# A change to a kernel

A Trainium2 kernel in raw Bass. Each change is traced through the code before it is run; then its result is given, and at the end why.

## The inputs

From the reference program:

~~~python
kernel_name = 'mk_recurrent_d1_jaxref_r8_f075e5'
~~~

The reference program's inputs, by name, type and shape:

~~~text
L0_attn_x: float32 [2, 1024, 128]
L0_attn_W_in: float32 [384, 128]
L0_attn_conv_w: float32 [192, 4]
L0_attn_conv_b: float32 [192]
L0_attn_W_gates: float32 [384, 192]
L0_attn_b_gates: float32 [384]
L0_attn_forget_base: float32 [192]
L0_attn_W_out: float32 [128, 192]
L0_ffn_Wqkv: float32 [6, 128, 3072]
L0_ffn_q_scale: float32 [6, 64]
L0_ffn_k_scale: float32 [6, 64]
L0_ffn_Wo: float32 [6, 1024, 128]
L0_ffn_ln_g: float32 [6, 128]
L0_ffn_ln_b: float32 [6, 128]
L0_ffn_W1: float32 [6, 128, 682]
L0_ffn_b1: float32 [6, 682]
L0_ffn_W2: float32 [6, 341, 128]
L0_ffn_b2: float32 [6, 128]
~~~

## The kernel

This version passes the check below. Parts that the changes do not touch are left out, as marked.

~~~python
import math
from contextlib import ExitStack
from dataclasses import dataclass
import numpy as np
import concourse.bass as bass
from concourse import mybir
F32 = mybir.dt.float32
I32 = mybir.dt.int32
F32R = mybir.dt.float32r
BF16 = mybir.dt.bfloat16
ALU = mybir.AluOpType
ACT = mybir.ActivationFunctionType
AX = mybir.AxisListType
P = 128
B, SEQ, DIM = 2, 1024, 128
TILES = SEQ // P
HIDDEN, CONV_K = 192, 4
HID_LO, HID_HI = P, HIDDEN - P
DEPTH, HEADS, DH, WINDOW = 6, 16, 64, 32
INNER = HEADS * DH
HP = HEADS // 2
FF = int(DIM * 4 * 2 / 3)
FF_CHUNKS = [(c, min(P, FF - c)) for c in range(0, FF, P)]
QK_SCALE = 8.0
MASKED = -1e30
LN_EPS = 1e-5
NORM_FLOOR_SQ = 1e-24
STEPS = DEPTH * TILES
# ... lines 29 to 36 stand in the diff
class Step:
    l: object
    t: int
    @property
    def fixed(self):
        return isinstance(self.l, int)
    @property
    def n(self):
        return self.l * TILES + self.t
    @property
    def tile(self):
        return self.t % TILES
    @property
    def layer(self):
        return self.l + self.t // TILES
    @property
    def first(self):
        return self.fixed and self.n == 0
    @property
    def past_first_layer(self):
        return not self.fixed or self.n >= TILES
    @property
    def last_layer(self):
        return self.fixed and self.l == DEPTH - 1
    def __add__(self, k):
        return Step(self.l, self.t + k)
    def __sub__(self, k):
# ... lines 64 to 87 stand in the diff
    for b in range(B):
        if valid(i - 2):
            order += [("probs", b, f) for f in range(2)]
# ... lines 91 to 93 left out
def pv_order(i):
    order = []
# ... lines 96 to 110 left out
def build(nc, a):
    with ExitStack() as ctx:
        def sb(name, shape, dt=F32):
            return ctx.enter_context(nc.sbuf_tensor(name, shape, dt))
        def sem(name):
            return ctx.enter_context(nc.semaphore(name))
        x = sb("x", [P, B, 1 + SEQ])
        xmid = sb("xmid", [P, B, 1 + SEQ])
        branch = sb("branch", [P, B, SEQ])
        ident = sb("ident", [P, P])
        eps_col = sb("eps_col", [P, 1])
# ... lines 122 to 128 stand in the diff
@dataclass(frozen=True)
class RecurrentTiles:
    w_in: object
    par: object
# ... lines 133 to 138 stand in the diff
            return ctx.enter_context(nc.sbuf_tensor(name, shape, dt))
        def sem(name):
            return ctx.enter_context(nc.semaphore(name))
# ... lines 142 to 158 left out
        with nc.Block() as block:
            @block.sync
            def _(sp):
                xin = a["x"].rearrange("b (t p) d -> p (b t) d", p=P)
                for q in range(X_PARTS):
                    sp.dma_start(xt(q * PART, PART).rearrange('p (t d) -> p t d', d=DIM), xin[:, q * PART:(q + 1) * PART, :]).then_inc(s_x[q], 16)
                sp.dma_start(ident[:, :], a["ident"]).then_inc(s_const, 16)
                sp.dma_start(w.rot[:, :, :], a["rot"]).then_inc(w.consts, 16)
# ... lines 167 to 169 left out
            def _(pool):
                nc.gpsimd.memset(eps_col[:, :], LN_EPS).then_inc(s_set, 1)
                nc.gpsimd.memset(rec.one_col[:, 0:1], 1.0 + 1e-6).then_inc(s_set, 1)
# ... lines 173 to 178 stand in the diff
                    w.split_low(nc.gpsimd, pool, 0, part)
            @block.vector
            def _(dve):
# ... lines 182 to 189 left out
                v.tensor_scalar(ve[:, :], mv[:, :, 1], LN_EPS, None, ALU.add).then_inc(s_ve, 1)
# ... lines 191 to 227 left out
def layer_tiles(nc, ctx, a, xmid):
    def sb(name, shape, dt=F32):
        return ctx.enter_context(nc.sbuf_tensor(name, shape, dt))
    def sem(name):
        return ctx.enter_context(nc.semaphore(name))
# ... lines 233 to 235 left out
    w.w_raw = sb("w_raw", [P, 3 * INNER])
    w.w_hi, w.w_lo = sb("w_hi", [P, 3 * INNER], F32R), sb("w_lo", [P, 3 * INNER], F32R)
    w.qk = per_stream("qk", [P, 2 * INNER])
    w.tokens = w.qk[0][:, :].rearrange("p (t d) -> p t d", d=DIM)
# ... lines 240 to 246 left out
    w.rot = sb("rot", [P, TILES, 4 * DH])
# ... lines 248 to 257 left out
    w.wqkv_in, w.hi_ready, w.lo_ready = [[sem(f"w{n}_{what}") for n in "qkv"] for what in ("loaded", "high", "low")]
# ... lines 259 to 272 left out
        row = a["scales"][bass.ds(l * 4 * DH, 4 * DH)]
# ... lines 274 to 288 left out
        for part in range(3):
# ... lines 290 to 310 left out
def layers(nc, a, x, xmid, branch, ident, w, rec):
    with ExitStack() as ctx:
        def sb(name, shape, dt=F32):
            return ctx.enter_context(nc.sbuf_tensor(name, shape, dt))
        def sem(name):
            return ctx.enter_context(nc.semaphore(name))
        def per_stream(name, shape):
            return [sb(f"{name}{b}", shape) for b in range(B)]
        w_hi, w_lo, wo, w1, w2, ln_gb, b2, b1, rot, scales, centre_w, mean_col, ones, v_own, v_back, qbd, kT, pbd = (
# ... lines 320 to 324 left out
        qk = w.qk
        xsh = per_stream("xsh", [P, P])
        xs_hi, xs_lo = ([sb(f"xs_{n}{b}", [P, P], F32R) for b in range(B)] for n in ("hi", "lo"))
        sq = sb("sq", [P, 2 * INNER])
        ss, rinv = (per_stream(n, [P, 2 * HEADS + B]) for n in ("ss", "rinv"))
        newt, floored, lnv = (sb(n, [P, 2 * HEADS + B]) for n in ("newt", "floored", "log_ss"))
        t2 = sb("t2", [P, 2 * INNER])
        qkr = per_stream("qkr", [P, 2 * INNER])
        v_new = per_stream("v_new", [P, INNER])
# ... lines 334 to 338 left out
        ps_qn = [ctx.enter_context(nc.psum_tensor(f"ps_qn{i}", [P, COLS], F32)) for i in range(2)]
# ... lines 340 to 359 stand in the diff
        VAR = P + B * P
        consts, cleared, centre_ready, lo_ready, wo_in, gb_in, w1_in, w2_in, b2_in = (
            w.consts, w.cleared, w.centre_ready, w.lo_ready, w.wo_in, w.gb_in, w.w1_in, w.w2_in, w.b2_in)
        qn_full, qn_done = [[sem(f"qn_{n}{i}") for i in range(2)] for n in ("filled", "evacuated")]
        tr_full, tr_done = [[sem(f"tr_{n}{i}") for i in range(2)] for n in ("filled", "evacuated")]
        pv_full, pv_done = [[sem(f"pv_{n}{i}") for i in range(2)] for n in ("filled", "evacuated")]
        def streams(name):
            return [sem(f"{name}{b}") for b in range(B)]
        tab_ready, mask_in, mask_ready, fx_in = sem("tab_ready"), sem("mask_loaded"), sem("mask_ready"), sem("fx_shifted")
        x_shifted, xs_high, xs_ready = map(streams, ("x_shifted", "xs_high", "xs_ready"))
        squared, ss_sum, newton, logged, rooted, added, qk_ready = map(streams, (
            "squared", "ss_sum", "newton", "logged", "rooted", "added", "qk_ready"))
        v_carried, v_moved, k_carried = map(streams, ("v_carried", "v_moved", "k_carried"))
        s_full, s_read = sem("scores_filled"), sem("scores_read")
        max_ready, exp_ready, sum_ready, rec_ready, probs_ready = map(streams, (
            "max_ready", "exp_ready", "sum_ready", "rec_ready", "probs_ready"))
# ... lines 376 to 383 stand in the diff
        def after_first(eng, semaphore, value, step):
            if not step.first:
                eng.wait_ge(semaphore, value)
        def wait_fill(eng, sems, order, i, what):
            if exists(order, i, what):
                bank, n = fill(order, i, what)
                eng.wait_ge(sems[bank], n)
# ... lines 391 to 409 left out
        with nc.Block() as block:
            @block.sync
            def _(sp):
# ... lines 413 to 448 left out
                def load_weights(i, b):
# ... lines 450 to 465 left out
                    elif (i.t, b) == (3, 1):
                        wait_fill(sp, qn_full, qn_order, i, ("up", 2))
                        w.load_w1(sp, l)
                        wait_fill(sp, qn_done, qn_order, i, ("up", 2))
# ... lines 470 to 475 left out
                def load_recurrent(i, b):
# ... lines 477 to 490 stand in the diff
                def half(i, b):
# ... lines 492 to 494 left out
                    shift_x(*next_tile(i, b))
# ... lines 496 to 501 stand in the diff
                steps(sp, half)
            @block.tensor
            def _(pe):
                mm, tr = nc.tensor.matmul, nc.tensor.transpose
                def flat(t):
                    return t[:, :, :].rearrange("p b t -> p (b t)")
                def next_bank(i, what):
                    bank, n = fill(qn_order, i, what)
                    ring_free(pe, qn_done, bank, n)
                    return bank
                def qkv(i, b, chunks):
# ... lines 513 to 517 left out
                    for c in chunks:
                        bank = next_bank(i, ("qkv", b, c))
                        part = slice(c * COLS, (c + 1) * COLS)
# ... lines 521 to 631 left out
                def ffn_centre(i):
# ... lines 633 to 637 left out
                    mm(ps_qn[bank][:, 0:B * P], centre_w[:, :], flat(fx), start=True, stop=True).then_inc(qn_full[bank], 1)
                def ffn_up(i, c):
# ... lines 640 to 646 left out
                    bank = next_bank(i, ("up", c))
# ... lines 648 to 709 stand in the diff
                    probs_v(i, b, 1)
# ... lines 711 to 713 left out
                    qkv(i, b, (3,))
# ... lines 715 to 726 stand in the diff
                        qkv(i, b, (4,))
                        ffn_broadcast(i)
# ... lines 729 to 736 stand in the diff
                steps(pe, half)
            @block.scalar
            def _(act):
# ... lines 740 to 749 left out
                def evac_probs(i, b, k):
# ... lines 751 to 758 left out
                    for u in range(2):
                        rows = slice(DH * u, DH * (u + 1))
# ... lines 761 to 835 left out
                def ffn_gelu(i, c):
# ... lines 837 to 840 left out
                    act.wait_ge(qn_full[bank], k)
# ... lines 842 to 844 left out
                    f(hid[0:w, c, :, :].rearrange("p b t -> p (b t)"), ps_qn[bank][0:w, B * P:2 * B * P], ACT.Gelu,
                      bias=b1[0:w, len(FF_CHUNKS) + c:len(FF_CHUNKS) + c + 1], scale=1.0).then_inc(gel_ready, 1)
                def rec_bank(i, what):
# ... lines 848 to 940 stand in the diff
                    wait_fill(act, qn_full, qn_order, Step(l - 1, TILES - 1), ("qkv", 1, 2 * part + 1))
                    w.split_high(round_weights, act, l, part)
                def half(i, b):
                    new_layer = i.t == TILES - 1 and b == 1 and not i.last_layer
                    inverse_root(*norm_tile(i, b), i - 3)
                    evac_probs(i, b, 0)
# ... lines 947 to 953 stand in the diff
                    square(i, b, 2)
                    exps(*softmax_tile(i, b))
# ... lines 956 to 989 stand in the diff
                def rotate(i, b, c):
                    if not valid(i):
                        return
                    k, part = c // 2, slice(c * COLS, (c + 1) * COLS)
                    bank, n = fill(qn_order, i, ("qkv", b, c))
                    if c % 2 == 0:
                        if b:
                            dve.wait_ge(added[0], 2 * i.n + k + 1)
                        elif not i.first:
                            dve.wait_ge(added[1], 2 * i.n + k - 1)
# ... lines 1000 to 1102 left out
                def decay_rates():
                    n = 0
                    fb, tmp = rec.par[:, :, 7:8], soft_tmp
                    def link(ins):
                        nonlocal n
                        n += 1
                        ins.then_inc(softplus, 1)
                        dve.wait_ge(softplus, n)
                    dve.wait_ge(rec_par_in, 16)
                    link(v.tensor_scalar(tmp[0][:, :, :], fb, -1.0, None, ALU.mult))
                    link(v.tensor_tensor(tmp[0][:, :, :], tmp[0][:, :, :], fb, ALU.max))
                    link(v.tensor_scalar(rec.half_b[:, :, :], rec.par[:, :, 5:7], 0.5, None, ALU.mult))
                    dve.wait_ge(softplus_exp, 1)
                    e = tmp[1]
                    link(v.tensor_scalar(tmp[2][:, :, :], e[:, :, :], 2.0, None, ALU.add))
                    link(v.reciprocal(tmp[3][:, :, :], tmp[2][:, :, :]))
                    link(v.tensor_tensor(tmp[3][:, :, :], tmp[3][:, :, :], e[:, :, :], ALU.mult))
                    link(v.tensor_tensor(tmp[4][:, :, :], tmp[3][:, :, :], tmp[3][:, :, :], ALU.mult))
                    link(v.tensor_scalar(tmp[5][:, :, :], tmp[4][:, :, :], 1.0 / 17, 1.0 / 15, ALU.mult, ALU.add))
                    for k in (13, 11, 9, 7, 5, 3, 1):
                        link(v.tensor_tensor(tmp[5][:, :, :], tmp[5][:, :, :], tmp[4][:, :, :], ALU.mult))
                        link(v.tensor_scalar(tmp[5][:, :, :], tmp[5][:, :, :], 1.0 / k, None, ALU.add))
                    link(v.tensor_tensor(tmp[5][:, :, :], tmp[5][:, :, :], tmp[3][:, :, :], ALU.mult))
                    link(v.tensor_scalar(tmp[6][:, :, :], fb, 0.0, None, ALU.max))
                    link(v.tensor_scalar(tmp[5][:, :, :], tmp[5][:, :, :], 2.0, None, ALU.mult))
# ... lines 1128 to 1177 stand in the diff
                    less_max(*soft)
                    for c in range(4):
# ... lines 1180 to 1185 stand in the diff
                        evac_v(i, b, 4)
                        evac_v(i, b, 5)
                    else:
# ... lines 1189 to 1191 left out
                        square_sums(i, b)
# ... lines 1193 to 1201 stand in the diff
            @block.gpsimd
            def _(pool):
                g = nc.gpsimd
                def tables(i):
                    if not valid(i):
                        return
                    if not i.first:
                        for c in (2, 3):
                            wait_fill(pool, qn_done, qn_order, i - 1, ("qkv", 1, c))
# ... lines 1211 to 1214 left out
                def floor(s, b, n):
                    lo, hi = root_span(s, b, n)
# ... lines 1217 to 1272 left out
                def spread_roots(i):
# ... lines 1274 to 1279 left out
                    g.tensor_tensor(diag[:, :, :], ident[:, :].unsqueeze(1).broadcast_to([P, B, P]),
                                    rinv[0][:, 2 * HEADS:].unsqueeze(2).broadcast_to([P, B, P]),
                                    ALU.mult).then_inc(diag_ready, 1)
                def low_x(t, b):
                    if not valid(t):
                        return
# ... lines 1286 to 1304 stand in the diff
                    newton_step(s, other, i - 3)
                    scale(s, other, 1)
                    scale(s, other, 0)
# ... lines 1308 to 1320 left out
                        tables(i + 1)
# ... lines 1322 to 1328 stand in the diff
                g.tensor_copy(mask_bf[:, :, :], fc[:, :, :]).then_inc(mask_ready, 1)
                g.tensor_copy(sel_bf[:, :], fsq[:, 0, :]).then_inc(mask_ready, 1)
                tables(Step(0, 0))
                low_x(Step(0, 0), 0)
                steps(pool, half)
def combine(nc, a, x, branch, ident, w):
    with ExitStack() as ctx:
        def sem(name):
            return ctx.enter_context(nc.semaphore(name))
# ... lines 1338 to 1345 left out
        def quarter(t, q, lead=0):
# ... lines 1347 to 1386 left out
    half = np.arange(0, DH, 2, dtype=f)
# ... lines 1388 to 1392 left out
    scale = np.power(base[None, :], power[:, None]).astype(f)
# ... lines 1394 to 1412 left out
        for row in range(WINDOW):
            spread[:, odd, row, odd, :, row] = 1.0
    return m.reshape(P, 2, P), spread.reshape(P, P)
def kernel(L0_attn_x, L0_attn_W_in, L0_attn_conv_w, L0_attn_conv_b, L0_attn_W_gates, L0_attn_b_gates,
# ... lines 1417 to 1424 left out
    rec_par = np.stack([by_channel[0:HID_LO], np.concatenate([by_channel[HID_LO:], by_channel[HID_LO:]])], 1)
# ... lines 1426 to 1430 left out
    b1 = np.asarray(L0_ffn_b1)
    for c, (r, m) in enumerate(FF_CHUNKS):
        small[:, 0:m, SM_VAL + c] = b1[:, r:r + m]
# ... lines 1434 to 1440 stand in the diff
        "x": arr(L0_attn_x), "w_in_t": arr(np.asarray(L0_attn_W_in).T), "w_gates_t": arr(w_gates_t),
        "w_out_t": arr(np.asarray(L0_attn_W_out).T), "rec_par": arr(rec_par), "Wqkv": arr(L0_ffn_Wqkv), "Wo": arr(L0_ffn_Wo),
# ... lines 1443 to 1449 stand in the diff
    r = run_bass_kernel_spmd(nc, [{f"in_{n}": v for n, v in arrays.items()}], core_ids=[0])
    return r.results[0]["out"]
~~~

## The check

Each version is built for the chip and then run in the instruction-level simulator with its race detector on. The run must end, and the outputs must be finite and agree with the reference within bounds. A version can fail by a data race, a semaphore race, a deadlock, NaN or inf, wrong values, a read of memory that it has not written, or a refusal by the build. The simulator fills memory that was never written with NaN and refuses most reads of bytes that still belong to an earlier tile.

## Change 1, to the kernel above

~~~diff
--- before.py
+++ after.py
@@ -29,8 +29,7 @@
 LOOP = 6
 DRAIN = 5
 COLS = 512
-REC_TILES = 4
-TOK = SEQ // REC_TILES
+REC_START = 42
 SM_G, SM_B, SM_B2, SM_VAL, SM_GATE = 0, 1, 2, 3, 6
 SMALL = 9
 @dataclass(frozen=True)
@@ -64,24 +63,26 @@
         return Step(self.l, self.t - k)
 def valid(step):
     return not step.fixed or 0 <= step.n < STEPS
+HIDDEN_AT, CONV_AT, RATES_AT, SCAN_AT, GATE_AT, OUT_AT = 0, 1, 3, 4, 5, 6
 def rec_tile(i, b, stage):
-    half = 2 * (i.n - STEPS) + b - stage
-    return half // 2 if half % 2 == 0 and 0 <= half // 2 < REC_TILES else None
-HIDDEN_AT, GATES_AT, SCAN_AT, OUT_AT = range(4)
-def rec_fills(i, b, stage, names):
+    half = 2 * (i.n - REC_START) + b - stage
+    return half // 2 if half % 2 == 0 and 0 <= half // 2 < TILES else None
+def rec_step(k, stage):
+    return Step(0, REC_START + k + stage // 2)
+def rec_fills(i, b, stage, *names):
     k = rec_tile(i, b, stage)
-    return [] if k is None else [(name, k, n) for name in names for n in range(2)]
+    return [] if k is None else [(name, k) for name in names]
 def qn_order(i):
     order = []
     for b in range(B):
         new = valid(i)
         up = b == 1 and valid(i - 4)
-        order += rec_fills(i, b, HIDDEN_AT, ["hidden"]) + rec_fills(i, b, GATES_AT, ["gate"])
         order += [("qkv", b, c) for c in range(4)] * new
         order += ["centre"] * (b == 0 and valid(i - 3))
+        order += rec_fills(i, b, HIDDEN_AT, "hidden") + rec_fills(i, b, OUT_AT, "branch")
+        order += rec_fills(i, b, GATE_AT, "gate") + rec_fills(i, b, RATES_AT, "decay", "admit")
         order += [("up", 0), ("up", 1)] * up + [("qkv", b, 4)] * new + [("up", 2)] * up
         order += [("qkv", b, 5)] * new
-        order += rec_fills(i, b, GATES_AT, ["rates", "rates_hi"]) + rec_fills(i, b, OUT_AT, ["branch"])
     return order
 def tr_order(i):
     order = []
@@ -122,7 +123,8 @@
         s_const = sem("const_loaded")
         w = layer_tiles(nc, ctx, a, xmid)
         rec = RecurrentTiles(sb("rec_w_in", [P, 2 * HIDDEN]), sb("rec_par", [P, 2, 8]), sb("rec_half_b", [P, 2, 2]),
-                             sb("rec_c4", [P, 2, 1]), sb("rec_one", [P, 2]))
+                             sb("rec_c4", [P, 2, 1]), sb("rec_one", [P, 2]), sb("rec_w_rates", [P, 7 * P]), sb("rec_w_out", [P, 3, P]),
+                             sb("rec_hidden", [P, 3, CONV_K - 1 + P]))
         normalise(nc, a, x, xmid, ident, eps_col, s_const, w, rec)
         layers(nc, a, x, xmid, branch, ident, w, rec)
         combine(nc, a, x, branch, ident, w)
@@ -133,6 +135,9 @@
     half_b: object
     c4: object
     one_col: object
+    w_rates: object
+    w_out: object
+    hidden: object
 def normalise(nc, a, x, xmid, ident, eps_col, s_const, w, rec):
     with ExitStack() as ctx:
         def sb(name, shape, dt=F32):
@@ -173,6 +178,8 @@
                 nc.gpsimd.memset(rec.one_col[:, 1:2], -math.log(2.0)).then_inc(s_set, 1)
                 nc.gpsimd.memset(x[:, :, 0:1], 0.0).then_inc(s_set, 1)
                 w.clear(nc.gpsimd)
+                nc.gpsimd.memset(rec.w_out[:, :, :], 0.0)
+                nc.gpsimd.memset(rec.hidden[:, :, :], 0.0)
                 pool.wait_ge(s_const, 16)
                 for part in range(3):
                     w.split_high(nc.gpsimd.tensor_copy, pool, 0, part)
@@ -340,20 +347,15 @@
         ps_tr = [ctx.enter_context(nc.psum_tensor(f"ps_tr{i}", [P, COLS], F32)) for i in range(2)]
         ps_s = ctx.enter_context(nc.psum_tensor("ps_s", [P, HP, 2, 2 * WINDOW], F32))
         ps_pv = [ctx.enter_context(nc.psum_tensor(f"ps_pv{i}", [P, COLS], F32)) for i in range(2)]
-        late = rot[:, :, :].rearrange("p t d -> p (t d)")
-        gate = w.w_raw[:, :].rearrange("p (g t) -> p g t", g=3)
-        GATE_COLS = 2 * P + B * P
-        wg_lo, wg_hi = late[:, 0:GATE_COLS], late[:, GATE_COLS:2 * GATE_COLS]
-        wo_lo, wo_hi = late[:, 2 * GATE_COLS:2 * GATE_COLS + DIM], late[:, 2 * GATE_COLS + DIM:2 * GATE_COLS + 2 * DIM]
-        def groups(flat, at, width=TOK):
-            return flat[:, at:at + 3 * width].rearrange("p (g t) -> p g t", g=3)
-        LEAD = CONV_K - 1
+        w_low, w_high = rec.w_rates[:, 0:4 * P], rec.w_rates[:, 4 * P:7 * P]
+        LEAD, HIDDEN_COLS = CONV_K - 1, CONV_K - 1 + P
+        def rec_buffer(n):
+            return w.w_raw[:, n * 3 * P:(n + 1) * 3 * P].rearrange("p (g t) -> p g t", g=3)
         soft_tmp = [sb(f"softplus{i}", [P, 2, 1]) for i in range(7)]
-        hidden = [groups(t, 3 * TOK, LEAD + TOK) for t in (t2, qk[1])]
-        conv, decay, admit, drive = groups(qk[1], 0), groups(t2, 0), groups(sq, 0), groups(sq, 3 * TOK)
-        state = [groups(t, 0) for t in v_new]
+        hidden, conv, drive = rec.hidden, [rec_buffer(0), rec_buffer(1)], [rec_buffer(2), rec_buffer(3)]
+        decay, admit, gate = rec_buffer(4), rec_buffer(5), rec_buffer(6)
         def token_tile(k):
-            return slice(k * TOK, (k + 1) * TOK)
+            return slice(k * P, (k + 1) * P)
         def stream_rows(b):
             return slice(HID_HI * b, HID_HI * (b + 1))
         DOWN = slice(P, P + B * P)
@@ -376,8 +378,8 @@
         diag_ready, fxn_ready, gel_ready = map(sem, ("diag_ready", "fxn_ready", "gelu_ready"))
         branch_in, rec_w, rec_wg, rec_par_in = sem("xn_copied"), sem("rec_w_loaded"), sem("rec_gate_w_loaded"), sem("rec_par_loaded")
         softplus, softplus_exp = sem("softplus"), sem("softplus_exp")
-        rec_clear, rec_conv, rec_alpha, rec_var, rec_log, rec_beta, rec_admit, rec_drive, rec_h, rec_gate = map(sem, (
-            "rec_clear", "rec_conv", "rec_alpha", "rec_var", "rec_log", "rec_beta", "rec_admit", "rec_drive", "rec_h", "rec_gate"))
+        rec_conv, rec_alpha, rec_var, rec_log, rec_beta, rec_admit, rec_drive, rec_h, rec_gate = map(sem, (
+            "rec_conv", "rec_alpha", "rec_var", "rec_log", "rec_beta", "rec_admit", "rec_drive", "rec_h", "rec_gate"))
         NEWTON = 5
         def cols(step, lead):
             return slice(step.tile * P + lead, step.tile * P + lead + P)
@@ -477,14 +479,11 @@
                     if (i.n, b) == (1, 0):
                         sp.dma_start(branch[:, :, :], x[:, :, 1:]).then_inc(branch_in, 16)
                         sp.dma_start(rec.w_in[:, :], a["w_in_t"]).then_inc(rec_w, 16)
-                        sp.dma_start(rec.par[:, :, :], a["rec_par"]).then_inc(rec_par_in, 16)
-                    if (i.n, b) == (STEPS - 1, 1):
-                        sp.wait_ge(tab_ready, STEPS)
-                        sp.dma_start(wg_lo, a["w_gates_t"][0:HID_LO, :]).then_inc(rec_wg, 16)
-                        sp.dma_start(wo_lo, a["w_out_t"][0:HID_LO, :]).then_inc(rec_wg, 16)
+                        sp.dma_start(w_low, a["w_gates_t"][0:HID_LO, :]).then_inc(rec_wg, 16)
+                        sp.dma_start(rec.w_out[:, 0, :], a["w_out_t"][0:HID_LO, :]).then_inc(rec_wg, 16)
                         for s in range(B):
-                            sp.dma_start(wg_hi[stream_rows(s), :], a["w_gates_t"][HID_LO:HIDDEN, :]).then_inc(rec_wg, 16)
-                            sp.dma_start(wo_hi[stream_rows(s), :], a["w_out_t"][HID_LO:HIDDEN, :]).then_inc(rec_wg, 16)
+                            sp.dma_start(w_high[stream_rows(s), :], a["w_gates_t"][HID_LO:HIDDEN, s * P:(s + 3) * P]).then_inc(rec_wg, 16)
+                            sp.dma_start(rec.w_out[stream_rows(s), 1 + s, :], a["w_out_t"][HID_LO:HIDDEN, :]).then_inc(rec_wg, 16)
                     if (i.n, b) == (STEPS, 1):
                         sp.wait_ge(qk_ready[0], 2 * STEPS)
                         sp.dma_start(w.tokens[:, :, :], a["x"].rearrange("b (t p) d -> p (b t) d", p=P)).then_inc(w.tokens_in, 16)
@@ -496,6 +495,7 @@
                     carry_k(i, b)
                     move_v(i, b)
                     load_weights(i, b)
+                sp.dma_start(rec.par[:, :, :], a["rec_par"]).then_inc(rec_par_in, 16)
                 sp.dma_start(fc[:, :, :], a["mask"]).then_inc(mask_in, 16)
                 sp.dma_start(fsq[:, 0, :], a["sel"]).then_inc(mask_in, 16)
                 shift_x(Step(0, 0), 0)
@@ -648,62 +648,64 @@
                     mm(ps_qn[bank][0:w, 0:B * P], w1[:, r:r + w], flat(fxn), start=True, stop=True)
                     mm(ps_qn[bank][0:w, B * P:2 * B * P], w1[:, FF + r:FF + r + w], flat(fxn),
                        start=True, stop=True).then_inc(qn_full[bank], 1)
-                def rec_from_x(i, b, what, stage, c0):
-                    k = rec_tile(i, b, stage)
+                def rec_hidden(i, b):
+                    k = rec_tile(i, b, HIDDEN_AT)
                     if k is None:
                         return
-                    if (what, k) == ("hidden", 0):
+                    if k == 0:
                         pe.wait_ge(rec_w, 16)
                         pe.wait_ge(branch_in, 16)
-                    bank = next_bank(i, (what, k, 0))
-                    mm(ps_qn[bank][:, :].rearrange("p (b t) -> p b t", b=B), rec.w_in[:, c0:c0 + HID_LO], branch[:, :, token_tile(k)],
-                       start=True, stop=True).then_inc(qn_full[bank], 1)
-                    bank = next_bank(i, (what, k, 1))
+                    lead = LEAD if k else 0
+                    tokens = slice(k * P - lead, (k + 1) * P)
+                    bank = next_bank(i, ("hidden", k))
+                    out = ps_qn[bank][:, 0:3 * HIDDEN_COLS].rearrange("p (g t) -> p g t", g=3)[:, :, LEAD - lead:]
+                    mm(out[:, 0:B, :], rec.w_in[:, HIDDEN:HIDDEN + HID_LO], branch[:, :, tokens], start=True, stop=True)
                     for s in range(B):
-                        last = mm(ps_qn[bank][stream_rows(s), 0:TOK], rec.w_in[:, c0 + HID_LO:c0 + HIDDEN], branch[:, s, token_tile(k)],
-                                  start=True, stop=True)
+                        last = mm(out[stream_rows(s), 2, :], rec.w_in[:, HIDDEN + HID_LO:2 * HIDDEN], branch[:, s, tokens], start=True, stop=True)
                     last.then_inc(qn_full[bank], 1)
-                def rec_low(out, weights, tile, s):
-                    mm(out, weights, tile[:, s, :], start=True, stop=False)
-                def rec_high(out, weights, tile, s):
-                    return mm(out, weights[stream_rows(s), :], tile[stream_rows(s), 2, :], start=False, stop=True)
+                def rec_gate_projection(i, b):
+                    k = rec_tile(i, b, GATE_AT)
+                    if k is None:
+                        return
+                    bank = next_bank(i, ("gate", k))
+                    out = ps_qn[bank][:, 0:3 * P].rearrange("p (g t) -> p g t", g=3)
+                    mm(out[:, 0:B, :], rec.w_in[:, 0:HID_LO], branch[:, :, token_tile(k)], start=True, stop=True)
+                    for s in range(B):
+                        last = mm(out[stream_rows(s), 2, :], rec.w_in[:, HID_LO:HIDDEN], branch[:, s, token_tile(k)], start=True, stop=True)
+                    last.then_inc(qn_full[bank], 1)
                 def rec_rates(i, b):
-                    k = rec_tile(i, b, GATES_AT)
+                    k = rec_tile(i, b, RATES_AT)
                     if k is None:
                         return
                     if k == 0:
                         pe.wait_ge(rec_wg, 6 * 16)
                     pe.wait_ge(rec_conv, 2 * CONV_K * (k + 1))
-                    banks = [next_bank(i, ("rates", k, s)) for s in range(B)]
-                    for what in range(2):
-                        part, c = slice(what * TOK, (what + 1) * TOK), slice(what * P, (what + 1) * P)
+                    y, banks = conv[k % 2], [next_bank(i, (what, k)) for what in ("decay", "admit")]
+                    out = [ps_qn[bank][:, 0:3 * P].rearrange("p (g t) -> p g t", g=3) for bank in banks]
+                    for n in range(2):
+                        mm(out[n][:, 0:B, :], w_low[:, (n + 1) * P:(n + 2) * P], y[:, 0:B, :], start=True, stop=False)
+                    for turn in range(2):
                         for s in range(B):
-                            rec_low(ps_qn[banks[s]][:, part], wg_lo[:, c], conv, s)
-                        for s in range(B):
-                            last = rec_high(ps_qn[banks[s]][:, part], wg_hi[:, c], conv, s)
-                            if what == 1:
-                                last.then_inc(qn_full[banks[s]], 1)
-                    banks = [next_bank(i, ("rates_hi", k, s)) for s in range(B)]
-                    cs = [slice((2 + s) * P, (3 + s) * P) for s in range(B)]
+                            n, rows = (s + turn) % 2, stream_rows(s)
+                            mm(out[n][:, s, :], w_high[rows, (n + 1 - s) * P:(n + 2 - s) * P], y[rows, 2, :], start=False, stop=(turn == 1))
                     for s in range(B):
-                        rec_low(ps_qn[banks[s]][:, 0:TOK], wg_lo[:, cs[s]], conv, s)
+                        mm(out[s][:, 2, :], w_low[:, 3 * s * P:(3 * s + 1) * P], y[:, s, :], start=True, stop=False)
                     for s in range(B):
-                        rec_high(ps_qn[banks[s]][:, 0:TOK], wg_hi[:, cs[s]], conv, s).then_inc(qn_full[banks[s]], 1)
+                        rows = stream_rows(s)
+                        mm(out[s][:, 2, :], w_high[rows, 2 * s * P:(2 * s + 1) * P], y[rows, 2, :], start=False, stop=True).then_inc(qn_full[banks[s]], 1)
                 def rec_output(i, b):
                     k = rec_tile(i, b, OUT_AT)
                     if k is None:
                         return
                     pe.wait_ge(rec_gate, k + 1)
-                    tile = gate[:, :, token_tile(k)]
-                    banks = [next_bank(i, ("branch", k, s)) for s in range(B)]
+                    bank = next_bank(i, ("branch", k))
+                    out = ps_qn[bank][:, 0:B * P].rearrange("p (s t) -> p s t", s=B)
+                    mm(out, rec.w_out[:, 0, :], gate[:, 0:B, :], start=True, stop=False)
                     for s in range(B):
-                        rec_low(ps_qn[banks[s]][:, 0:TOK], wo_lo, tile, s)
-                    for s in range(B):
-                        rec_high(ps_qn[banks[s]][:, 0:TOK], wo_hi, tile, s).then_inc(qn_full[banks[s]], 1)
+                        last = mm(out[:, s, :], rec.w_out[:, 1 + s, :], gate[:, 2, :], start=False, stop=(s == B - 1))
+                    last.then_inc(qn_full[bank], 1)
                 def half(i, b):
                     transpose_probs(i, b)
-                    rec_from_x(i, b, "hidden", HIDDEN_AT, HIDDEN)
-                    rec_from_x(i, b, "gate", GATES_AT, 0)
                     qkv(i, b, (0, 1))
                     probs_v(i, b, 0)
                     mask(i, b)
@@ -715,12 +717,16 @@
                     if b == 0:
                         ffn_centre(i)
                         transpose_qk(i, b, 1)
+                        rec_hidden(i, b)
                         out_projection(i, b)
+                        rec_output(i, b)
                         transpose_qk(i, b, 0)
                         qkv(i, b, (4,))
                     else:
                         out_projection(i, b)
+                        rec_gate_projection(i, b)
                         transpose_qk(i, b, 1)
+                        rec_rates(i, b)
                         ffn_up(i, 0)
                         ffn_up(i, 1)
                         transpose_qk(i, b, 0)
@@ -729,8 +735,6 @@
                         ffn_up(i, 2)
                     qkv(i, b, (5,))
                     scores(i, b)
-                    rec_rates(i, b)
-                    rec_output(i, b)
                 pe.wait_ge(cleared, 1)
                 pe.wait_ge(centre_ready, 1)
                 pe.wait_ge(mask_ready, 2)
@@ -848,93 +852,79 @@
                     bank, n = fill(qn_order, i, what)
                     act.wait_ge(qn_full[bank], n)
                     return bank
-                def both_streams(bank):
-                    return ps_qn[bank][:, :].rearrange("p (b t) -> p b t", b=B)
+                def rec_groups(bank, width=P):
+                    return ps_qn[bank][:, 0:3 * width].rearrange("p (g t) -> p g t", g=3)
+                def rec_softplus():
+                    act.wait_ge(softplus, 2)
+                    f(soft_tmp[1][:, :, :], soft_tmp[0][:, :, :], ACT.Exp, scale=-1.0).then_inc(softplus_exp, 1)
                 def rec_hidden(i, b):
                     k = rec_tile(i, b, HIDDEN_AT)
                     if k is None:
                         return
-                    tile, old = hidden[k % 2], hidden[(k - 1) % 2]
-                    if k == 0:
-                        act.wait_ge(rec_clear, 1)
-                        act.wait_ge(added[1], 2 * STEPS)
-                    else:
-                        if k == 1:
-                            act.wait_ge(qk_ready[1], 2 * STEPS)
-                        else:
-                            act.wait_ge(rec_conv, 2 * CONV_K * (k - 1))
-                        for n in range(2):
-                            wait_fill(act, qn_done, qn_order, i - 1, ("hidden", k - 1, n))
-                        f(tile[:, :, 0:LEAD], old[:, :, TOK:TOK + LEAD], ACT.Copy)
-                    bank = rec_bank(i, ("hidden", k, 0))
-                    f(tile[:, 0:B, LEAD:], both_streams(bank), ACT.Copy).then_inc(qn_done[bank], 1)
-                    bank = rec_bank(i, ("hidden", k, 1))
-                    f(tile[:, 2, LEAD:], ps_qn[bank][:, 0:TOK], ACT.Copy).then_inc(qn_done[bank], 1)
+                    if k > 0:
+                        act.wait_ge(rec_conv, 2 * CONV_K * k)
+                    lead = LEAD if k else 0
+                    bank = rec_bank(i, ("hidden", k))
+                    f(hidden[:, :, LEAD - lead:], rec_groups(bank, HIDDEN_COLS)[:, :, LEAD - lead:], ACT.Copy).then_inc(qn_done[bank], 1)
                 def rec_gelu(i, b):
-                    k = rec_tile(i, b, GATES_AT)
+                    k = rec_tile(i, b, GATE_AT)
                     if k is None:
                         return
-                    if k == 0:
-                        act.wait_ge(lo_ready[2], DEPTH)
-                    bank = rec_bank(i, ("gate", k, 0))
-                    f(gate[:, 0:B, token_tile(k)], both_streams(bank), ACT.Gelu).then_inc(qn_done[bank], 1)
-                    bank = rec_bank(i, ("gate", k, 1))
-                    f(gate[:, 2, token_tile(k)], ps_qn[bank][:, 0:TOK], ACT.Gelu).then_inc(qn_done[bank], 1)
+                    if k > 0:
+                        wait_fill(act, qn_full, qn_order, rec_step(k - 1, OUT_AT), ("branch", k - 1))
+                    bank = rec_bank(i, ("gate", k))
+                    f(gate, rec_groups(bank), ACT.Gelu).then_inc(qn_done[bank], 1)
                 def rec_tanh(i, b):
-                    k = rec_tile(i, b, GATES_AT)
+                    k = rec_tile(i, b, RATES_AT)
                     if k is None:
                         return
                     if k == 0:
                         act.wait_ge(softplus, 3)
-                        act.wait_ge(ss_sum[1], STEPS)
                     else:
                         act.wait_ge(rec_h, 3 * k)
-                    for s in range(B):
-                        bank = rec_bank(i, ("rates", k, s))
-                        f(decay[:, s, :], ps_qn[bank][:, 0:TOK], ACT.Tanh, bias=rec.half_b[:, 0, 0:1], scale=0.5)
-                        f(admit[:, s, :], ps_qn[bank][:, TOK:2 * TOK], ACT.Tanh, bias=rec.half_b[:, 0, 1:2],
-                          scale=0.5).then_inc(qn_done[bank], 1)
-                    for s in range(B):
-                        bank = rec_bank(i, ("rates_hi", k, s))
-                        mine, other = stream_rows(s), stream_rows(1 - s)
-                        f(decay[mine, 2, :], ps_qn[bank][mine, 0:TOK], ACT.Tanh, bias=rec.half_b[mine, 1, 0:1], scale=0.5)
-                        f(admit[mine, 2, :], ps_qn[bank][other, 0:TOK], ACT.Tanh, bias=rec.half_b[other, 1, 1:2],
-                          scale=0.5).then_inc(qn_done[bank], 1)
+                    bank = rec_bank(i, ("decay", k))
+                    lo, hi = stream_rows(0), stream_rows(1)
+                    z = rec_groups(bank)
+                    f(decay[:, 0:B, :], z[:, 0:B, :], ACT.Tanh, bias=rec.half_b[:, 0, 0:1], scale=0.5)
+                    f(decay[lo, 2, :], z[lo, 2, :], ACT.Tanh, bias=rec.half_b[lo, 1, 0:1], scale=0.5)
+                    f(admit[lo, 2, :], z[hi, 2, :], ACT.Tanh, bias=rec.half_b[hi, 1, 1:2], scale=0.5).then_inc(qn_done[bank], 1)
+                    bank = rec_bank(i, ("admit", k))
+                    z = rec_groups(bank)
+                    f(admit[:, 0:B, :], z[:, 0:B, :], ACT.Tanh, bias=rec.half_b[:, 0, 1:2], scale=0.5)
+                    f(decay[hi, 2, :], z[hi, 2, :], ACT.Tanh, bias=rec.half_b[hi, 1, 0:1], scale=0.5)
+                    f(admit[hi, 2, :], z[lo, 2, :], ACT.Tanh, bias=rec.half_b[lo, 1, 1:2], scale=0.5).then_inc(qn_done[bank], 1)
                 def rec_decay(i, b):
-                    k = rec_tile(i, b, GATES_AT)
+                    k = rec_tile(i, b, SCAN_AT)
                     if k is None:
                         return
                     if k == 0:
                         act.wait_ge(softplus, 27)
-                    for s in range(B):
-                        wait_fill(act, qn_done, qn_order, i, ("rates", k, s))
-                    f(decay[:, 0:B, :], decay[:, 0:B, :], ACT.Exp, bias=rec.c4[:, 0, :], scale=rec.c4[:, 0, :]).then_inc(rec_alpha, 1)
-                    for s in range(B):
-                        wait_fill(act, qn_done, qn_order, i, ("rates_hi", k, s))
-                    f(decay[:, 2, :], decay[:, 2, :], ACT.Exp, bias=rec.c4[:, 1, :], scale=rec.c4[:, 1, :]).then_inc(rec_alpha, 1)
-                def rec_softplus(i, b):
-                    if rec_tile(i, b, HIDDEN_AT) == 0:
-                        act.wait_ge(softplus, 2)
-                        f(soft_tmp[1][:, :, :], soft_tmp[0][:, :, :], ACT.Exp, scale=-1.0).then_inc(softplus_exp, 1)
+                    for what in ("decay", "admit"):
+                        wait_fill(act, qn_done, qn_order, rec_step(k, RATES_AT), (what, k))
+                    for pg, rows in ((0, slice(0, B)), (1, slice(B, 3))):
+                        f(decay[:, rows, :], decay[:, rows, :], ACT.Exp, bias=rec.c4[:, pg, :], scale=rec.c4[:, pg, :]).then_inc(rec_alpha, 1)
+                    if k >= 2:
+                        act.wait_ge(rec_gate, k - 1)
+                    act.wait_ge(rec_alpha, 2 * (k + 1))
+                    f(drive[k % 2], decay, ACT.Square).then_inc(rec_var, 1)
+                def rec_beta_log(i, b):
+                    k = rec_tile(i, b, SCAN_AT)
+                    if k is None:
+                        return
+                    act.wait_ge(rec_var, k + 1)
+                    f(drive[k % 2], drive[k % 2], ACT.Ln, bias=rec.one_col[:, 0:1], scale=-1.0).then_inc(rec_log, 1)
                 def rec_beta_half(i, b):
                     k = rec_tile(i, b, SCAN_AT)
                     if k is None:
                         return
-                    act.wait_ge(rec_alpha, 2 * (k + 1))
-                    if k > 0:
-                        act.wait_ge(rec_h, 3 * k)
-                    f(drive, decay, ACT.Square).then_inc(rec_var, 1)
-                    act.wait_ge(rec_var, k + 1)
-                    f(drive, drive, ACT.Ln, bias=rec.one_col[:, 0:1], scale=-1.0).then_inc(rec_log, 1)
                     act.wait_ge(rec_log, k + 1)
-                    f(drive, drive, ACT.Exp, bias=rec.one_col[:, 1:2], scale=0.5).then_inc(rec_beta, 1)
+                    f(drive[k % 2], drive[k % 2], ACT.Exp, bias=rec.one_col[:, 1:2], scale=0.5).then_inc(rec_beta, 1)
                 def rec_output(i, b):
                     k = rec_tile(i, b, OUT_AT)
                     if k is None:
                         return
-                    for s in range(B):
-                        bank = rec_bank(i, ("branch", k, s))
-                        f(branch[:, s, token_tile(k)], ps_qn[bank][:, 0:TOK], ACT.Copy).then_inc(qn_done[bank], 1)
+                    bank = rec_bank(i, ("branch", k))
+                    f(branch[:, :, token_tile(k)], rec_groups(bank)[:, 0:B, :], ACT.Copy).then_inc(qn_done[bank], 1)
                 def round_weights(out, weights):
                     return f(out, weights, ACT.Copy)
                 def split_high(l, part):
@@ -947,7 +937,6 @@
                     square(i, b, 0)
                     evac_probs(i, b, 1)
                     square(i, b, 1)
-                    rec_hidden(i, b)
                     evac_pv(i, b)
                     if i.t == 0 and b == 0 and i.past_first_layer:
                         split_high(i.layer, 2)
@@ -956,34 +945,35 @@
                     square(i, b, 3)
                     if b == 0:
                         ffn_square(i)
-                    rec_softplus(i, b)
-                    rec_beta_half(i, b)
                     if b == 1 and valid(i - 4):
                         nc.scalar.preload_act_table(ACT.Gelu)
                     rec_gelu(i, b)
                     evac_k(i, b)
+                    rec_tanh(i, b)
                     if b == 1:
                         ffn_gelu(i, 0)
                         ffn_gelu(i, 1)
                     round_x(*next_tile(i, b))
+                    rec_decay(i, b)
+                    rec_hidden(i, b)
+                    rec_beta_log(i, b)
+                    rec_output(i, b)
+                    rec_beta_half(i, b)
                     if new_layer:
                         split_high(i.layer + 1, 0)
                     evac_q(i, b)
                     if b == 1:
                         ffn_gelu(i, 2)
-                    rec_tanh(i, b)
                     if b == 1 and valid(i - 4):
                         nc.scalar.preload_act_table_set("natural_log_exp_and_others")
                     if new_layer:
                         split_high(i.layer + 1, 1)
-                    rec_decay(i, b)
-                    rec_output(i, b)
                 act.wait_ge(cleared, 1)
                 round_x(Step(0, 0), 0)
                 nc.scalar.preload_act_table_set("natural_log_exp_and_others")
+                rec_softplus()
                 steps(act, half)
-                for s in range(B):
-                    wait_fill(act, qn_done, qn_order, Step(DEPTH - 1, TILES + DRAIN - 1), ("branch", REC_TILES - 1, s))
+                wait_fill(act, qn_done, qn_order, rec_step(TILES - 1, OUT_AT), ("branch", TILES - 1))
             @block.vector
             def _(dve):
                 v = nc.vector
@@ -1128,50 +1118,39 @@
                     link(v.tensor_tensor(tmp[6][:, :, :], tmp[6][:, :, :], tmp[5][:, :, :], ALU.add))
                     link(v.tensor_scalar(rec.c4[:, :, :], tmp[6][:, :, :], -4.0, None, ALU.mult))
                 def rec_conv1d(i, b):
-                    k = rec_tile(i, b, HIDDEN_AT)
+                    k = rec_tile(i, b, CONV_AT)
                     if k is None:
                         return
                     if k == 0:
-                        decay_rates()
-                        dve.wait_ge(qk_ready[1], 2 * STEPS)
-                    else:
-                        dve.wait_ge(rec_admit, k)
-                    for n in range(2):
-                        wait_fill(dve, qn_done, qn_order, i, ("hidden", k, n))
+                        dve.wait_ge(lo_ready[2], DEPTH)
+                    if k >= 2:
+                        dve.wait_ge(rec_admit, k - 1)
+                    wait_fill(dve, qn_done, qn_order, rec_step(k, HIDDEN_AT), ("hidden", k))
                     for c in range(CONV_K):
                         for pg, rows in ((0, slice(0, B)), (1, slice(B, 3))):
-                            src, y = hidden[k % 2][:, rows, c:c + TOK], conv[:, rows, :]
+                            src, y = hidden[:, rows, c:c + P], conv[k % 2][:, rows, :]
                             if c == 0:
                                 v.tensor_scalar(y, src, rec.par[:, pg, 0:1], rec.par[:, pg, 4:5], ALU.mult, ALU.add).then_inc(rec_conv, 1)
                             else:
                                 dve.wait_ge(rec_conv, 2 * CONV_K * k + 2 * (c - 1) + pg + 1)
                                 v.scalar_tensor_tensor(y, src, rec.par[:, pg, c:c + 1], y, ALU.mult, ALU.add).then_inc(rec_conv, 1)
-                def rec_admit_conv(i, b):
-                    k = rec_tile(i, b, GATES_AT)
-                    if k is None:
-                        return
-                    for name in ("rates", "rates_hi"):
-                        for s in range(B):
-                            wait_fill(dve, qn_done, qn_order, i, (name, k, s))
-                    v.scalar_tensor_tensor(admit, admit, 1.0, conv, ALU.add, ALU.mult).then_inc(rec_admit, 1)
                 def rec_scan(i, b):
                     k = rec_tile(i, b, SCAN_AT)
                     if k is None:
                         return
+                    for what in ("decay", "admit"):
+                        wait_fill(dve, qn_done, qn_order, rec_step(k, RATES_AT), (what, k))
+                    v.scalar_tensor_tensor(admit, admit, 1.0, conv[k % 2], ALU.add, ALU.mult).then_inc(rec_admit, 1)
                     dve.wait_ge(rec_admit, k + 1)
                     dve.wait_ge(rec_beta, k + 1)
-                    v.tensor_tensor(drive, drive, admit, ALU.mult).then_inc(rec_drive, 1)
+                    h = drive[k % 2]
+                    v.tensor_tensor(h, h, admit, ALU.mult).then_inc(rec_drive, 1)
                     dve.wait_ge(rec_drive, k + 1)
-                    if k < B:
-                        dve.wait_ge(v_moved[k], STEPS * 32)
-                        dve.wait_ge(v_carried[k], STEPS * 16)
-                    else:
-                        dve.wait_ge(rec_gate, k - 1)
                     if k > 0:
                         dve.wait_ge(rec_h, 3 * k)
                     for c in range(3):
-                        first = 0.0 if k == 0 else state[(k - 1) % 2][:, c, TOK - 1:TOK]
-                        v.tensor_tensor_scan(state[k % 2][:, c, :], decay[:, c, :], drive[:, c, :], first, ALU.mult, ALU.add).then_inc(rec_h, 1)
+                        first = 0.0 if k == 0 else drive[(k - 1) % 2][:, c, P - 1:P]
+                        v.tensor_tensor_scan(h[:, c, :], decay[:, c, :], h[:, c, :], first, ALU.mult, ALU.add).then_inc(rec_h, 1)
                 def half(i, b):
                     soft = softmax_tile(i, b)
                     maxima(*soft)
@@ -1180,6 +1159,7 @@
                         rotate(i, b, c)
                     row_sums(*soft)
                     row_recips(*soft)
+                    rec_conv1d(i, b)
                     if b == 0:
                         square_sums(i, b)
                         take_out0(i)
@@ -1193,9 +1173,8 @@
                         ffn_gate(i, 2)
                         evac_v(i, b, 5)
                         take_out1(i)
-                    rec_conv1d(i, b)
-                    rec_admit_conv(i, b)
                     rec_scan(i, b)
+                decay_rates()
                 dve.wait_ge(consts, 16)
                 steps(dve, half)
                 wait_fill(dve, pv_done, pv_order, Step(DEPTH - 1, TILES + DRAIN - 1), ("out", 0))
@@ -1286,19 +1265,13 @@
                     pool.wait_ge(xs_high[b], t.n + 1)
                     g.tensor_tensor(xs_lo[b][:, :], xsh[b][:, :], xs_hi[b][:, :].bitcast(F32),
                                     ALU.subtract).then_inc(xs_ready[b], 1)
-                def rec_clear_lead(i, b):
-                    if (i.n, b) == (STEPS - 1, 1):
-                        pool.wait_ge(added[1], 2 * STEPS)
-                        g.memset(hidden[0][:, :, 0:LEAD], 0.0).then_inc(rec_clear, 1)
                 def rec_gated(i, b):
-                    k = rec_tile(i, b, SCAN_AT)
+                    k = rec_tile(i, b, GATE_AT)
                     if k is None:
                         return
-                    for n in range(2):
-                        wait_fill(pool, qn_done, qn_order, i - 1, ("gate", k, n))
+                    wait_fill(pool, qn_done, qn_order, i, ("gate", k))
                     pool.wait_ge(rec_h, 3 * (k + 1))
-                    part = gate[:, :, token_tile(k)]
-                    g.tensor_tensor(part, part, state[k % 2], ALU.mult).then_inc(rec_gate, 1)
+                    g.tensor_tensor(gate, gate, drive[k % 2], ALU.mult).then_inc(rec_gate, 1)
                 def half(i, b):
                     s, other = norm_tile(i, b)
                     new_layer = i.t == TILES - 1 and b == 1 and not i.last_layer
@@ -1322,7 +1295,6 @@
                     floor(i, b, i - 3)
                     if new_layer:
                         w.split_low(g, pool, i.layer + 1, 1)
-                    rec_clear_lead(i, b)
                     rec_gated(i, b)
                 pool.wait_ge(consts, 16)
                 pool.wait_ge(mask_in, 2 * 16)
@@ -1434,7 +1406,7 @@
         small[:, 0:m, SM_GATE + c] = b1[:, FF + r:FF + r + m]
     gates_t = np.asarray(L0_attn_W_gates).T
     forget, admit = gates_t[:, 0:HIDDEN], gates_t[:, HIDDEN:]
-    w_gates_t = np.concatenate([forget[:, 0:HID_LO], admit[:, 0:HID_LO], forget[:, HID_LO:], admit[:, HID_LO:],
+    w_gates_t = np.concatenate([forget[:, HID_LO:], admit[:, HID_LO:], forget[:, 0:HID_LO], admit[:, 0:HID_LO],
                                 admit[:, HID_LO:], forget[:, HID_LO:]], 1)
     mask, sel = mask_constants()
     arrays = {
@@ -1443,7 +1415,7 @@
         "W1": arr(L0_ffn_W1), "W2": arr(L0_ffn_W2), "scales": arr(scales), "small": small,
         "rot": rotary_constants(), "mask": mask, "sel": sel, "no_keys": np.zeros((P, HP, WINDOW), np.float32), "ident": np.eye(P, dtype=np.float32),
     }
-    nc = bacc.Bacc("TRN2", target_bir_lowering=False, num_devices=1)
+    nc = bacc.Bacc("TRN2", target_bir_lowering=False, num_devices=1, dynamic_dma_scratch_size=1024)
     aps = {n: nc.dram_tensor(f"in_{n}", v.shape, F32, kind="ExternalInput").ap() for n, v in arrays.items()}
     aps["out"] = nc.dram_tensor("out", (B, SEQ, DIM), F32, kind="ExternalOutput").ap()
     build(nc, aps)
~~~

### Trace

1. The diff, hunk by hunk.
 - `REC_START = 42` replaces `REC_TILES` and `TOK`.
 - Stages become hidden 0, conv 1, rates 3, scan 4, gate 5, out 6. `qn_order` gets single-bank fills.
 - New SBUF: `rec_w_rates`, `rec_w_out`, `rec_hidden`. Two Pool memsets are added.
 - Work buffers move into `w_raw`. `rec_clear` goes.
 - The weight DMAs move to step 1, and `rec_par` goes first on SP.
 - PE, ACT, DVE and Pool recurrent functions are rewritten and re-placed.
 - The gate weight column order changes. The DMA scratch becomes 1024.

2. Stage times. Tile k has hidden at (42+k, b=0), conv at (42+k, 1), rates at (43+k, 1), scan at (44+k, 0), gate at (44+k, 1), out at (45+k, 0). For k=7 the output is at step 52, and the last step is `Step(DEPTH - 1, TILES + DRAIN - 1)`, n = 40+12 = 52. All tiles fit. `rec_step` gives 42+k+stage//2, the same step numbers.

3. Does the PE issue match `qn_order`? For b=0 the order is qkv0-3, centre, hidden, branch, qkv4, qkv5. PE emits centre, `rec_hidden`, `rec_output`, qkv4, qkv5. For b=1 the order is gate, decay, admit, up0, up1, qkv4, up2, qkv5, and PE emits gate projection, rates, ups. They agree. `fill` itself is left out, so its treatment of steps 42 to 47 cannot be checked; it already handles orders that vary in the drain.

4. Space and shapes. New bytes per partition are 3584 + 1536 + 1572 = 6692, while the scratch argument falls to 1024. The full total cannot be formed. Buffers in `w_raw`: 7*384 = 2688 of 3072 columns. The hidden bank uses 3*131 = 393 of 512 columns, with N = 262 moving columns. Legal.

5. Are `w_raw` bytes free? The first writer is conv at (42, 1), behind `dve.wait_ge(lo_ready[2], DEPTH)`. The old code let gelu write all of `w_raw` after that same count, which marks the last split of the last layer. Pool's earlier splits precede it on its queue. ACT's first write there (tanh 0) follows rates, which follow `rec_conv`. Ordered.

6. Hidden tile. At k=0, lead=0: columns 3..130 are written and columns 0..2 hold the memset zeros. At k=1, tokens 125..255 fill all 131 columns. ACT waits `rec_conv >= 8k`, so conv k-1 has finished reading the single buffer. Could `branch` tokens of tile k-1 already be outputs? Output k-1 is written at step 44+k, while hidden k is read at 42+k and evacuated by ACT itself. Gate k reads at 44+k and output k follows through `rec_gate`. No overlap.

7. The two memsets carry no increment. The DMA to `w_out` and the readers of `hidden` are in the next `nc.Block()`, and later Pool work in the same block is waited on. The block's closing code is not printed, but this kernel passes tensors such as `x` between blocks on it.

8. Weight columns. The new order is block 0 = (forget high, admit high), 1 = forget low, 2 = admit low, 3 = (admit high, forget high). `w_high` for s=0 holds blocks 0-2, for s=1 blocks 1-3. For n=1, s=1 the index n+1-s = 1 gives block 2, admit low. Group 2, s=1: `w_low[:, 3P:4P]` and `w_high` index 2 both give block 3. The tanh reads take forget from lo rows of bank 0 and from hi rows of bank 1, and admit from the opposite rows with matching bias rows. Correct. The DMA count is 1+1+4 = 6, matching `6 * 16`.

9. Written bits in `rec_rates`. `start=True` on groups 0 and 1, then two `start=False` adds per bank. Only afterwards does group 2 issue `start=True`, which clears bits for the bank while groups 0 and 1 are complete. Its add follows at once. In `rec_output` one start covers 256 columns and both adds land there; `w_out`'s unused halves are zero. Sums are right.

10. Row tiles. The turns issue (rows 0-63, bank 0), (64-127, bank 1), (0-63, bank 1), (64-127, bank 0). The second and third are different row tiles into one bank, back to back. The Trainium skill's PSUM page says such writes may collide when they run at once. The TensorE page says matmuls end in issue order but may overlap across row groups. This stays a real risk on silicon; whether the checker models overlap inside PE's queue is not shown.

11. Conv double buffer. Conv k≥2 waits `rec_admit >= k-1`, so admit k-2 is done, and that followed PE's rates k-2. The admit instruction reads conv k on the same DVE: PE waited `rec_conv >= 8(k+1)`, ACT waited PE, DVE waits `qn_done`. Ordered by that chain.

12. Decay, admit, drive. Tanh k waits `rec_h >= 3k`, so scan k-1 is done with both. Square k into `drive[k%2]` waits `rec_gate >= k-1`, so Pool has read state k-2; scan k-1's initial column is covered by the tanh wait. The scan is in place element by element, and its inputs start in one quadrant. Gate k is written after the branch k-1 fill completes, so PE has read it.

13. Deadlock. b=0: qkv4 needs the hidden bank; ACT reaches `rec_hidden` after `evac_k` and before `evac_q`, and PE issues transpose 1 before them. `rec_output` needs the centre bank, whose evacuation lines are left out. The SBUF tensors `fc` and `fsq` suggest an early copy. b=1: admit needs gate's bank, freed by `rec_gelu`, which precedes `evac_k`; up0 and up1 need tanh, placed before `ffn_gelu`. `rec_gated` k needs `rec_h` from the previous half. DVE's scan needs beta, which ACT produces before anything that depends on later DVE work. No cycle in the printed lines.

14. Softplus start. DVE waits `rec_par_in`, a DMA now before the loops. ACT waits softplus 2 after `round_x`, which needs only the SP shift and clearing. DVE's link count is 3+5+14+5 = 27, matching the wait of 27. Deleted waits on `qk_ready`, `added`, `v_moved` and `tab_ready` belonged to reused buffers that are no longer touched.

15. Weighing. The chains close in the printed lines. What remains is the adjacent row-tile pair, the unseen `fill` and the centre evacuation. The riskiest new access is conv's write into `w_raw` while the layers still run, closed by `dve.wait_ge(lo_ready[2], DEPTH)`. The forecast is a pass, with a bank conflict as the likeliest failure.

Verdict before the run: it passes the check (chance of passing: 72 in 100).

### Result

The version failed with a data race.

~~~text
PsumBankConflict: PSUM bank conflict (core 0): PE WRITE(ps_qn1) and the earlier PE WRITE(ps_qn1) both use PSUM bank 1, partitions 0-31, and nothing orders them: the earlier instruction is PE instruction #10410 and engine PE is only synchronized with PE instructions through #10390. PSUM collision: two Tensor Engine matmuls from different row tiles (stationary operands at SBUF partitions 64 and 0, tiling mode 64x128) write the same PSUM bank quadrant (partitions 0-127 and 0-127) without ordering. The PE array runs different row tiles of one tiling mode concurrently; on trn2 this is NRT error 1004 (PSUM_COLLISION) at 4 or more fp32 columns per matmul and silently wrong sums at 1-2 columns.
Prior Instruction I-15615 :  PE Matmult out=[dt.float32@ps_qn1_set+128:[[512, 128], [1, 128]]] in=[dt.float32@w_raw_set+196864:[[3072, 64], [1, 128]], dt.float32@rec_w_rates_set+57984:[[896, 64], [1, 128]]] start_tensor_calc=False stop_tensor_calc=False tile_size=(64, 128) tile_position=(64, 0) 
Current Instruction I-15616 :  PE Matmult out=[dt.float32@ps_qn1_set:[[512, 128], [1, 128]]] in=[dt.float32@w_raw_set+256:[[3072, 64], [1, 128]], dt.float32@rec_w_rates_set+768:[[896, 64], [1, 128]]] start_tensor_calc=False stop_tensor_calc=True tile_size=(64, 128) tile_position=(0, 0) 
~~~

## Trying a fix

Step 10 found this: prior I-15615 is the turn 0, `s = 1` write at tile_position (64, 0), current I-15616 the turn 1, `s = 0` write at (0, 0), both into ps_qn1. Turns 0 and 1 also mix tiles in the other bank. One bank per stream cures both.

~~~diff
--- before.py
+++ after.py
@@ -684,9 +684,9 @@
                     out = [ps_qn[bank][:, 0:3 * P].rearrange("p (g t) -> p g t", g=3) for bank in banks]
                     for n in range(2):
-                        mm(out[n][:, 0:B, :], w_low[:, (n + 1) * P:(n + 2) * P], y[:, 0:B, :], start=True, stop=False)
-                    for turn in range(2):
                         for s in range(B):
-                            n, rows = (s + turn) % 2, stream_rows(s)
-                            mm(out[n][:, s, :], w_high[rows, (n + 1 - s) * P:(n + 2 - s) * P], y[rows, 2, :], start=False, stop=(turn == 1))
+                            mm(out[s][:, n, :], w_low[:, (n + 1) * P:(n + 2) * P], y[:, s, :], start=True, stop=False)
+                        for s in range(B):
+                            rows = stream_rows(s)
+                            mm(out[s][:, n, :], w_high[rows, (n + 1 - s) * P:(n + 2 - s) * P], y[rows, 2, :], start=False, stop=True)
                     for s in range(B):
                         mm(out[s][:, 2, :], w_low[:, 3 * s * P:(3 * s + 1) * P], y[:, s, :], start=True, stop=False)
@@ -886,10 +886,12 @@
                     lo, hi = stream_rows(0), stream_rows(1)
                     z = rec_groups(bank)
-                    f(decay[:, 0:B, :], z[:, 0:B, :], ACT.Tanh, bias=rec.half_b[:, 0, 0:1], scale=0.5)
+                    f(decay[:, 0, :], z[:, 0, :], ACT.Tanh, bias=rec.half_b[:, 0, 0:1], scale=0.5)
+                    f(admit[:, 0, :], z[:, 1, :], ACT.Tanh, bias=rec.half_b[:, 0, 1:2], scale=0.5)
                     f(decay[lo, 2, :], z[lo, 2, :], ACT.Tanh, bias=rec.half_b[lo, 1, 0:1], scale=0.5)
                     f(admit[lo, 2, :], z[hi, 2, :], ACT.Tanh, bias=rec.half_b[hi, 1, 1:2], scale=0.5).then_inc(qn_done[bank], 1)
                     bank = rec_bank(i, ("admit", k))
                     z = rec_groups(bank)
-                    f(admit[:, 0:B, :], z[:, 0:B, :], ACT.Tanh, bias=rec.half_b[:, 0, 1:2], scale=0.5)
+                    f(decay[:, 1, :], z[:, 0, :], ACT.Tanh, bias=rec.half_b[:, 0, 0:1], scale=0.5)
+                    f(admit[:, 1, :], z[:, 1, :], ACT.Tanh, bias=rec.half_b[:, 0, 1:2], scale=0.5)
                     f(decay[hi, 2, :], z[hi, 2, :], ACT.Tanh, bias=rec.half_b[hi, 1, 0:1], scale=0.5)
                     f(admit[hi, 2, :], z[lo, 2, :], ACT.Tanh, bias=rec.half_b[lo, 1, 1:2], scale=0.5).then_inc(qn_done[bank], 1)
~~~

Bank `s` now receives half-height writes only from `stream_rows(s)`, group 2 included, mixed with full-height writes as in the kernel that passed. Each sum finishes before the next `start=True` in its bank clears the bits. ACT reads forget from group 0 and admit from group 1; group 2, the ring fills and the increments are unchanged, and no space is added. The remaining risk is a fault in scan, gate or output, which may first run after this point. Chance of passing: 77 in 100.

The patched version passed the check.

The run confirms that the patched version passes the whole check, later recurrent stages included; it was not run on a chip. The patch cures the fault and adds no wait. It gives up the two-stream layout: four low matmuls replace two, and ACT makes eight `Tanh` calls per tile instead of six. The fill names "decay" and "admit" now only label the banks of streams 0 and 1.

## Why change 1 failed

The rule that decides the case is in the message and on the Trainium skill's PSUM page: different row tiles of one tiling mode run concurrently and may not write one bank quadrant together, disjoint columns or not. Before the change, `rec_high` always paired `stream_rows(s)` with `banks[s]`.

A chip would be harmed too: the page measures error 1004 at 4 or more fp32 columns, and these matmuls have 128.

The trace in hindsight. Step 10 is the one that went wrong. It listed the exact pair, "(64-127, bank 1), (0-63, bank 1)", then left it open with "whether the checker models overlap inside PE's queue is not shown", and step 15 forecast a pass. The PSUM page leaves it to software to synchronize different row tiles. No `wait_ge` stands inside the `turn` loop.

The removed line `rec_high(ps_qn[banks[s]][:, part], wg_hi[:, c], conv, s)` could have served as the comparison.

Step 10 called only the second and third writes a pair in one bank. It passed over the first and fourth, in bank 0, with two matmuls between them and equally without a wait. The patched version has neither pair.

Step 7 closed partly on what the kernel already does with other tensors. The two bare memsets are unchanged in the patched version, and it passed, so the check finds no fault in them.

To carry over. When matmuls with K below 128 are reordered or banks are regrouped, list for each PSUM bank the K and the operand start partitions of the matmuls that write it. Two different row tiles of one tiling mode that write one bank quadrant with nothing ordering them can collide, even in disjoint columns and in issue order on PE.
